# A change to a kernel

A Trainium2 kernel in raw Bass. Each change is traced through the code before it is run; then its result is given, and at the end why.

## The inputs

The reference program's inputs, by name, type and shape:

~~~text
x: float32 [128, 64, 128]
ctx_1024: float32 [128, 64, 128]
mask_Bx1xS2_ik1: int32 [128, 1, 64]
L0_attn_norm_w: float32 [128]
L0_attn_w_in: float32 [4624, 128]
L0_attn_conv_w: float32 [256, 4]
L0_attn_conv_b: float32 [256]
L0_attn_A_log: float32 [16]
L0_attn_dt_bias: float32 [16]
L0_attn_D_skip: float32 [256]
L0_attn_w_out: float32 [128, 256]
L0_attn_w_write: float32 [128, 128]
L0_attn_w_read: float32 [128, 128]
L0_attn_decay: float32 []
L0_xattn_Wq: float32 [128, 128]
L0_xattn_bq: float32 [128]
L0_xattn_Wk: float32 [128, 128]
L0_xattn_bk: float32 [128]
L0_xattn_Wv: float32 [128, 128]
L0_xattn_bv: float32 [128]
L0_xattn_Wo: float32 [128, 128]
L0_xattn_bo: float32 [128]
L0_xattn_g0: float32 [128]
L0_xattn_beta0: float32 [128]
L0_ffn_w1: float32 [512, 128]
L0_ffn_conv_w: float32 [512, 1, 3]
L0_ffn_conv_b: float32 [512]
L0_ffn_w2: float32 [128, 512]
~~~

## The kernel

This version passes the check below. Parts that the changes do not touch are left out, as marked.

~~~python
import concourse.bass as bass
from concourse import mybir
from contextlib import ExitStack
import numpy as np
F32 = mybir.dt.float32
BF16 = mybir.dt.bfloat16
F32R = mybir.dt.float32r
I32 = mybir.dt.int32
ALU = mybir.AluOpType
ACT = mybir.ActivationFunctionType
AX = mybir.AxisListType
D = 128
L = 64
SEQS = 128
GS = 8
T = 4
GT = GS * L
NG = SEQS // GS
H = 16
E = 16
HH = H // 2
JJ = 2
K_CONV = 4
FF = 512
FB = FF // 128
# ... lines 26 to 30 left out
MASKED = -1.0e30
LOOP_FROM, LOOP_TO = 4, 14
V_MOVES = H
MAGIC = 12582912.0
# ... lines 35 to 38 left out
        self.sem, self.per = sem, per_group
    def at(self, group, events):
        value = group * self.per + events
        return max(value, 0) if isinstance(value, int) else value
class Chain:
    def __init__(self, sem, per_group):
        self.sem, self.per, self.k = sem, per_group, 0
    def link(self, eng, group, ins):
        self.k = self.k % self.per + 1
        ins.then_inc(self.sem, 1)
        eng.wait_ge(self.sem, group * self.per + self.k)
A_XT, A_DT, A_VAL, A_GATE, A_VT, A_USES = 1, 2, (3, 4), (5, 6), 7, 8
C_K, C_VW, C_OUT, C_ST, C_VV, C_ACC, C_X1, C_Q, C_SC, C_EW, C_O = range(1, 12)
C_USES = C_O
D_XQ, D_H, D_U, D_QT, D_Y, D_USES = 1, 2, (6, 7, 10, 12), (8, 9, 13, 14), (11, 15), 15
def active(group):
    return not isinstance(group, int) or 0 <= group < NG
def build(nc, x, ctx_t, mask, norm_w, wb, wc, w_val, w_gate, w_dt, conv_w, conv_b, d_skip, a_log, dt_bias,
          w_out, w_write, w_read, decay, wq, bq, wk, bk, wv_t, bv, wo, bo, g0, beta0,
          w1_t, f_conv_w, f_conv_b, w2_t, ident,
          mask_lhs, mask_rhs, dec_lhs, dec_rhs, dec_sel, scan_keep, mem_exp, mem_mask, out):
    ctx = ExitStack()
    with ctx:
        def sb(name, shape, dt=F32):
            return ctx.enter_context(nc.sbuf_tensor(name, shape, dt))
        def pb(name):
            return ctx.enter_context(nc.psum_tensor(name, [128, 512], F32))
# ... lines 66 to 72 stand in the diff
        wvg_lo = sb("wvg_lo", [128, 2 * JJ, 128], F32R)
        wdt = sb("wdt", [128, DT_ROWS])
        cw = sb("cw", [128, JJ, K_CONV])
        cb = sb("cb", [128, JJ])
        dsk = sb("dsk", [128, JJ])
        neg_a = sb("neg_a", [DT_ROWS, 1])
        dtb = sb("dtb", [DT_ROWS, 1])
        keep = sb("keep", [DT_ROWS, GT])
        wout = sb("wout", [128, JJ, 128])
# ... lines 82 to 91 left out
        w1 = sb("w1", [128, FF], F32R)
# ... lines 93 to 117 left out
        v_bd = [sb(f"v_bd{i}", [128, GS, HH, 2 * E]) for i in range(2)]
        gT = [sb(f"gT{i}", [128, JJ, GT]) for i in range(2)]
        P = sb("P", [128, 2, H, HALF * L])
        decL = sb("decL", [128, GS, 128], BF16)
        decR = sb("decR", [128, HH, GS, L], BF16)
        selL = sb("selL", [128, 128], BF16)
        negR = sb("negR", [128, HH * L], BF16)
        sel = sb("sel", [DT_ROWS, HH + 2])
        Lm = sb("Lm", [128, 2, 512])
        ML = sb("ML", [128, 2, 512])
        yd = sb("yd", [128, JJ, HALF * L])
# ... lines 129 to 137 stand in the diff
        kT = sb("kT", [128, GT])
        vw = sb("vw", [128, T, 128])
        r1 = sb("r1", [128, T, 128])
        st_c = sb("st_c", [128, T, 6])
        mv_c = sb("mv_c", [128, T, 2])
        ve_c = sb("ve_c", [128, T])
        rs_c = sb("rs_c", [128, T])
        x1 = sb("x1", [128, T, 128])
        x1T = vv[:, :, :].rearrange("p t d -> p (t d)")
        qT = sb("qT", [128, GT])
        sc = sb("sc", [128, T, L])
        mx = sb("mx", [128, T])
# ... lines 150 to 152 left out
        o = sb("o", [128, T, 128])
        x2 = [sb(f"x2_{i}", [128, T, 128]) for i in range(2)]
        am = sb("am", [128, T])
        qs = sb("qs", [128, T])
        xq_hi = sb("xq_hi", [128, GT], F32R)
        xq_lo = sb("xq_lo", [128, GT], F32R)
        fa = sb("fa", [128, 2, GS, L])
        u = sb("u", [128, FB, GT])
        um = sb("um", [128, T])
# ... lines 162 to 168 stand in the diff
        mv_d = sb("mv_d", [128, T, 2])
        ve_d = sb("ve_d", [128, T])
        rs_d = sb("rs_d", [128, T])
        x3 = sb("x3", [128, T, 128])
        pP = [pb("pP0"), pb("pP1")]
        pA, pDec, pM, pY, pC, pD = (pb(n) for n in ("pA", "pDec", "pM", "pY", "pC", "pD"))
        s_head = sem("head_weights_loaded")
        s_w = sem("weights_loaded")
        s_later = sem("later_weights_loaded")
# ... lines 178 to 181 left out
        def sig(name, per):
            return Signal(sem(name), per)
# ... lines 184 to 202 left out
        dec_ready = sig("dec_ready", 2)
        p_mm = sig("p_mm", H)
        p_copied = sig("p_copied", H)
        dec_mm = sig("dec_mm", UNITS)
        L_ready = sig("L_ready", UNITS)
        m_mm = sig("m_mm", UNITS)
        ML_ready = sig("ML_ready", UNITS)
        y_mm = sig("y_mm", UNITS)
        yd_ready = sig("yd_ready", 2)
# ... lines 212 to 226 stand in the diff
        o2_ready = sig("o2_ready", 1)
        xq_ready = sig("xq_ready", 1)
        xq_hi_ready = sig("xq_hi_ready", 1)
        d_mm = sig("d_mm", D_USES)
        d_read = sig("d_read", D_USES)
        f_base = sig("f_base", FB)
        f_tanh = sig("f_tanh", FB)
        u_most_ready = sig("u_most_ready", FB - 1)
# ... lines 235 to 248 stand in the diff
        ch_u = Chain(sem("ch_u"), FB - 1)
        ch_o = Chain(sem("ch_o"), 1)
        ch_exp = Chain(sem("ch_exp"), 1)
        wb_s = P[:, 0, 0:8, :].rearrange("p a b -> p (a b)").rearrange("p (h d) -> p h d", d=128)
        wc_s = P[:, 1, 0:8, :].rearrange("p a b -> p (a b)").rearrange("p (h d) -> p h d", d=128)
        w_write_s, w_read_s, wvt_s, wo_s = (u[:, 0, 128 * k:128 * k + 128] for k in range(4))
        bv_s, decay_s, a_log_s = u[:, 1, 0:1], u[:, 1, 1:2], u[0:DT_ROWS, 1, 2:3]
        wvg = fa[:, 1, :, :].rearrange("p a b -> p (a b)").rearrange("p (k d) -> p k d", d=128)
# ... lines 257 to 264 left out
        loads = [
            (id_f[:, :], ident), (nw[:, :], norm_w), (wvg[:, 0:JJ, :], w_val), (wvg[:, JJ:2 * JJ, :], w_gate),
            (wdt[:, :], w_dt), (dtb[:, :], dt_bias), (a_log_s, a_log), (cw[:, :, :], conv_w),
            (cb[:, :], conv_b), (keep[:, :], scan_keep), (mask_lhs_s, mask_lhs), (mask_rhs_s, mask_rhs),
            (dec_lhs_s, dec_lhs), (dec_rhs_s, dec_rhs), (sel[:, :], dec_sel), (dsk[:, :], d_skip),
        ]
        later_loads = [
            (decay_s, rows(decay)), (w_write_s, w_write), (w_read_s, w_read), (wvt_s, wv_t), (wo_s, wo),
            (bv_s, bv), (w1_f, w1_t), (w2_f, w2_t), (mem_exp_s, mem_exp), (mem_mask_s, mem_mask),
# ... lines 274 to 279 stand in the diff
        POOL_SETUP, ACT_FIRST, ACT_SETUP, PE_SETUP = 10, 5, 9, 5
        DVE_FIRST, DVE_MIDDLE, DVE_SETUP = 7, 12, 29
        block = ctx.enter_context(nc.Block())
        def iterations(eng, body, weights_ready=None):
            for g in range(-1, LOOP_FROM):
                body(g, g % 2)
                if g == -1 and weights_ready:
                    weights_ready()
# ... lines 288 to 294 left out
        def flat(ap):
            return ap.rearrange("p a b -> p (a b)")
        def seqs(ap):
            return ap.rearrange("p (s l) -> p s l", l=L)
        def tiles(ap):
            return ap.rearrange("p (t d) -> p t d", d=128)
        def each_tile(row):
            return row.unsqueeze(1).broadcast_to([128, T, 128])
        @block.sync
        def _(sp):
            def load_x(n):
                if active(n):
                    sp.wait_ge(xs_ready.sem, xs_ready.at(n - 1, 1))
# ... lines 308 to 317 stand in the diff
                    sp.dma_start(ctxT[:, :], ctx_t[c]).then_inc(ctx_loaded.sem, 16)
            def move_v(n, par):
                if active(n):
                    for jj in range(JJ):
                        sp.wait_ge(vT_ready.sem, vT_ready.at(n, jj + 1))
                        for q in range(4):
                            for h2 in range(2):
                                hh = 4 * jj + q
                                sp.dma_start(v_nat[E * hh:E * hh + E, :, h2, :],
                                             seqs(vT[par][32 * q + E * h2:32 * q + E * h2 + E, jj, :]))\
                                  .then_inc(v_nat_ready.sem, 16)
            def store(d):
                if active(d):
                    sp.wait_ge(x3_ready.sem, x3_ready.at(d, 1))
                    sp.dma_start(out[d], x3[:, :, :]).then_inc(stored.sem, 16)
            sp.dma_start(wb_s, wb).then_inc(s_head, 16)
            load_x(0)
            for dst, src in loads[ON_ACT:]:
                sp.dma_start(dst, src).then_inc(s_w, 16)
            load_x(1)
            for dst, src in later_loads[ON_ACT:]:
                sp.dma_start(dst, src).then_inc(s_later, 16)
# ... lines 340 to 345 left out
            iterations(sp, body)
            sp.wait_ge(stored.sem, stored.at(NG - 1, 16))
        @block.gpsimd
        def _(pool):
# ... lines 350 to 360 left out
            def softplus_sum(n):
                pool.wait_ge(ln_ready.sem, ln_ready.at(n, 1))
                pool.tensor_tensor(z_dt[:, :], z_dt[:, :], sp_dt[:, :], ALU.add).then_inc(sp_ready.sem, 1)
            def cum_rest(n):
                pool.wait_ge(cum_hi_ready.sem, cum_hi_ready.at(n, 1))
                pool.tensor_tensor(cum[:, :], cum[:, :], cum3_f, ALU.subtract).then_inc(cum_rest_ready.sem, 1)
            def gate_y(g, par, half):
                if active(g):
# ... lines 369 to 372 left out
                    pool.tensor_tensor(Yg[:, :, lo:lo + HALF * L], yd[:, :, :],
                                       gT[par][:, :, lo:lo + HALF * L], ALU.mult)\
                        .then_inc(Yg_ready.sem, 1)
            def silu(chain, group, v, pre):
                chain.link(pool, group, pool.tensor_tensor(v, v, pre, ALU.mult))
                return pool.tensor_tensor(v, v, pre, ALU.add)
            def value_silu(n, par, jj):
                pool.wait_ge(val_tanh.sem, val_tanh.at(n, jj + 1))
                silu(ch_v, n, vT[par][:, jj, :], flat(conv[:, :, :])).then_inc(vT_ready.sem, 1)
            def ffn_silu(d, c):
                pool.wait_ge(f_tanh.sem, f_tanh.at(d, c + 1))
                silu(ch_u, d, u[:, c, :], flat(fa[:, c % 2, :, :])).then_inc(u_most_ready.sem, 1)
# ... lines 385 to 387 left out
            def x1_shifted(c):
                pool.wait_ge(x1_ready.sem, x1_ready.at(c, 1))
                pool.tensor_tensor(r1[:, :, :], x1[:, :, :], each_tile(beta_b[:, :]), ALU.add)\
                    .then_inc(x1b_ready.sem, 1)
            def attention_added(c):
                pool.wait_ge(on_ready.sem, on_ready.at(c, 1))
                ch_o.link(pool, c, pool.tensor_tensor(o[:, :, :], o[:, :, :], each_tile(g0_b[:, :]), ALU.mult))
                pool.wait_ge(x1b_ready.sem, x1b_ready.at(c, 1))
                pool.tensor_tensor(o[:, :, :], o[:, :, :], r1[:, :, :], ALU.add).then_inc(o2_ready.sem, 1)
# ... lines 397 to 408 left out
            pool.tensor_copy(decL[MASK_ROWS, :, :], mask_lhs_s.unsqueeze(1).broadcast_to([32, GS, 128]))\
# ... lines 410 to 442 left out
        def _(act):
# ... lines 444 to 448 left out
            for b in range(4):
                act.wait_ge(s_pe0, b + 1)
                act.activation(flat(G_hi[:, 4 * b:4 * b + 4, :]), pP[b % 2][:, :], ACT.Copy)\
# ... lines 452 to 455 left out
            def copy_p(n, half, pair):
                if not active(n):
                    return
                k = HH * half + pair
# ... lines 460 to 462 left out
                act.activation(flat(P[:, half, 2 * pair:2 * pair + 2, :]), pP[k % 2][:, :], ACT.Copy)\
# ... lines 464 to 468 left out
            def conv_bias(n, jj):
                act.wait_ge(a_mm.sem, a_mm.at(n, A_VAL[jj]))
                act.wait_ge(vT_ready.sem, vT_ready.at(n, jj))
                act.activation(conv[:, :, :], seqs(pA[:, :]), ACT.Identity,
                               bias=cb[:, jj:jj + 1], scale=cw[:, jj, K_CONV - 1:K_CONV])\
                   .then_inc(conv_base.sem, 1)
            def value_tanh(n, par, jj):
# ... lines 476 to 478 left out
                act.activation(vT[par][:, jj, :], flat(conv[:, :, :]), ACT.Tanh, scale=0.5)\
                   .then_inc(val_tanh.sem, 1)
            def norm_weight(n, par):
                act.wait_ge(a_mm.sem, a_mm.at(n, A_XT))
                act.wait_ge(m_mm.sem, m_mm.at(n - 2, UNITS))
                act.activation(xn_hi[par][:, :], pA[:, :], ACT.Copy, scale=nw[:, 0:1])
                act.activation(flat(xnT[par][:, :, :]), pA[:, :], ACT.Copy, scale=nw[:, 0:1])\
                   .then_inc(a_read.sem, 1)
            def rms_apply(n):
# ... lines 488 to 491 left out
                for t in range(T):
                    last = act.activation(xs[:, t, :], x_in[:, t, :], ACT.Copy, scale=rstd_a[:, t:t + 1])
                last.then_inc(xs_ready.sem, 1)
            def softplus_parts(n):
                act.wait_ge(a_mm.sem, a_mm.at(n, A_DT))
                act.wait_ge(cum_ready.sem, cum_ready.at(n - 1, 1))
                act.activation(z_dt[:, :], pA[0:DT_ROWS, :], ACT.Relu, bias=dtb[:, 0:1])
                act.activation(na_dt[:, :], pA[0:DT_ROWS, :], ACT.Abs, bias=dtb[:, 0:1]).then_inc(a_read.sem, 1)
            def softplus_log(n):
                act.wait_ge(a_read.sem, a_read.at(n, A_DT))
                ch_exp.link(act, n, act.activation(na_dt[:, :], na_dt[:, :], ACT.Exp, scale=-1.0))
                act.activation(sp_dt[:, :], na_dt[:, :], ACT.Ln, bias=1.0).then_inc(ln_ready.sem, 1)
# ... lines 504 to 507 left out
            def place_v(n, par, half):
                act.wait_ge(a_mm.sem, a_mm.at(n, A_VT + half))
                act.wait_ge(y_mm.sem, y_mm.at(n - 2, UNITS))
                for h2 in range(2):
                    rows_h2 = slice(64 * h2, 64 * h2 + 64)
                    last = act.activation(
                        v_bd[par][rows_h2, HALF * half:HALF * half + HALF, :, E * h2:E * h2 + E],
                        pA[rows_h2, :].rearrange("p (s h e) -> p s h e", s=HALF, h=HH), ACT.Copy)
                last.then_inc(a_read.sem, 1)
            def cum_high(n):
                act.wait_ge(run_ready.sem, run_ready.at(n, 1))
                act.wait_ge(dec_ready.sem, dec_ready.at(n - 1, 2))
                act.activation(cum[:, :], run_dt[:, :], ACT.Copy, scale=neg_a[:, 0:1])
                act.activation(cum3_f, run_dt[:, :], ACT.Copy, scale=neg_a[:, 0:1]).then_inc(cum_hi_ready.sem, 1)
            def cum_middle(n):
                act.wait_ge(cum_rest_ready.sem, cum_rest_ready.at(n, 1))
                act.activation(cum3_f[32:64], cum[32:64, :], ACT.Copy)
                act.activation(cum3_f[64:DT_ROWS], cum[64:DT_ROWS, :], ACT.Copy).then_inc(cum_mid_ready.sem, 1)
            def copy_xq_hi(d):
                act.wait_ge(d_mm.sem, d_mm.at(d, D_XQ))
                act.activation(xq_hi[:, :], pD[:, :], ACT.Copy).then_inc(xq_hi_ready.sem, 1)
            def ffn_bias(d, c):
                act.wait_ge(d_mm.sem, d_mm.at(d, D_H + c))
                if c >= 2:
                    act.wait_ge(u_most_ready.sem, u_most_ready.at(d, c - 1))
                act.activation(fa[:, c % 2, :, :], seqs(pD[:, :]), ACT.Identity,
                               bias=fcb[:, c:c + 1], scale=fcw[:, c, 1:2]).then_inc(f_base.sem, 1)
            def ffn_tanh(d, c):
                act.wait_ge(d_read.sem, d_read.at(d, D_H + c))
                act.activation(u[:, c, :], flat(fa[:, c % 2, :, :]), ACT.Tanh, scale=0.5)\
# ... lines 538 to 545 stand in the diff
                act.activation(qa[:, t % 2, :], qa[:, t % 2, :], ACT.Copy, scale=us[:, t:t + 1], bias=MAGIC)\
                   .then_inc(rounded.sem, 1)
            def copy_qT(d, t):
# ... lines 549 to 561 stand in the diff
                    last = act.activation(ew[mine, :, mine], sc[mine, :, :], ACT.Exp)
                last.then_inc(ew_ready.sem, 1)
            rms_apply(0)
            act.wait_ge(s_dve0, DVE_FIRST)
            def memory_mask():
                act.activation(decR[MASK_ROWS, :, :, :].rearrange("p h s l -> p (h s) l"),
                               mask_rhs_s.unsqueeze(1).broadcast_to([32, HH * GS, L]), ACT.Copy)\
                   .then_inc(s_act0, 1)
                act.wait_ge(s_later, LATER_LOADED)
                act.activation(e_decay, decay_s, ACT.Exp, scale=-1.0).then_inc(s_act0, 1)
                act.wait_ge(s_act0, ACT_FIRST + 2)
                act.activation(ln1p, e_decay, ACT.Ln, bias=1.0).then_inc(s_act0, 1)
# ... lines 574 to 577 left out
            def body(g, par):
                n, c, d, e = g + 1, g - 1, g - 2, g - 3
                A, B, C, Df, De = (active(k) for k in (n, g, c, d, e))
                for s in range(UNITS):
# ... lines 582 to 588 left out
                    if Df and s == 5:
# ... lines 590 to 593 left out
                    if Df:
# ... lines 595 to 602 left out
                    if C:
                        if s == 0:
                            copy_c(c, C_K, kT[:, :], pC[:, :], ACT.Identity, bias=bk_s[:, 0:1])
                        if s == 1:
                            copy_c(c, C_OUT, outT[:, 0:GT], pC[:, :])
                        if s == 2:
                            copy_c(c, C_VV, flat(vv[:, :, :]), pC[:, :])
                        if s == 4:
                            copy_c(c, C_X1, x1T, pC[:, :])
                        if s == 6:
                            copy_c(c, C_EW, flat(ewT[:, :, :]), pC[:, :])
                    if Df:
# ... lines 615 to 625 left out
                    if Df and s in (2, 3):
                        ffn_tanh(d, 2 * s - 4)
                    copy_p(pn, half, pair + 1)
                    if Df and s in (6, 7):
                        quant_hidden(d, s - 4)
                    if Df:
# ... lines 632 to 644 left out
                    if C:
                        if s == 0:
                            copy_c(c, C_VW, flat(vw[:, :, :]), pC[:, :])
                        if s == 4:
                            copy_c(c, C_Q, qT[:, :], pC[:, :], ACT.Identity, bias=bq_s[:, 0:1],
# ... lines 650 to 652 left out
                    if Df and s in (2, 3):
# ... lines 654 to 664 left out
        def _(dve):
            def stats(chain, group, src, st, mv):
                for t in range(T):
                    last = dve.bn_stats(st[:, t, :], src[:, t, :])
                chain.link(dve, group, last)
# ... lines 670 to 672 left out
                chain.link(dve, group, last)
            def rms_stats(n):
# ... lines 675 to 678 left out
                ch_z.link(dve, n, dve.tensor_tensor(ms_a[:, :], mv_a[:, :, 0], mv_a[:, :, 0], ALU.mult))
                dve.scalar_tensor_tensor(ms_a[:, :], ms_a[:, :], RMS_EPS, mv_a[:, :, 1], ALU.add, ALU.add)\
# ... lines 681 to 684 left out
            def step0(ins):
                done[0] += 1
                ins.then_inc(s_dve0, 1)
                dve.wait_ge(s_dve0, done[0])
            step0(dve.tensor_copy(flat(wvg_hi[:, :, :]), flat(wvg[:, :, :])))
            step0(dve.tensor_tensor(flat(wvg_lo[:, :, :]), flat(wvg[:, :, :]),
                                    flat(wvg_hi[:, :, :]).bitcast(F32), ALU.subtract))
            for b in range(4):
                dve.wait_ge(s_act0, b + 1)
                four = slice(4 * b, 4 * b + 4)
                step0(dve.tensor_tensor(flat(G_lo[:, four, :]), pP[b % 2][:, :],
                                        flat(G_hi[:, four, :]).bitcast(F32), ALU.subtract))
            dve.wait_ge(s_act0, ACT_FIRST)
            step0(dve.tensor_scalar(neg_a[:, :], neg_a[:, :], -1.0, None, ALU.mult))
            assert done[0] == DVE_FIRST
            dve.wait_ge(s_pool0, POOL_SETUP)
            def weight_sums():
                dve.wait_ge(s_later, LATER_LOADED)
                dve.wait_ge(s_act0, ACT_FIRST + 3)
                step0(dve.tensor_scalar(log_gamma, ln1p, -1.0, None, ALU.mult))
                step0(dve.memset(ones, 1.0))
                step0(dve.tensor_scalar(bv_cols, ones, bv_s, None, ALU.mult))
                step0(dve.tensor_reduce(ws[:, 0:1], w1_f, AX.X, ALU.add, apply_absolute_value=True))
# ... lines 708 to 715 stand in the diff
                dve.wait_ge(s_pe0, PE_SETUP)
                step0(dve.tensor_scalar(wmem[:, :], pC[:, 0:128], 0.5, None, ALU.mult))
                step0(dve.tensor_copy(wvo[:, :], pC[:, 128:256]))
                step0(dve.tensor_tensor(bo_b[:, :], pC[:, 256:384], bo_b[:, :], ALU.add))
                step0(dve.tensor_scalar(w_mean, pC[:, 384:386], 1.0 / (FF * D), 1e-5, ALU.mult, ALU.max))
                step0(dve.reciprocal(w_scale, w_mean))
                for k, w, dst in ((0, w1_f, w1[:, :]), (1, w2_f, w2[:, :, :].rearrange("p c n -> p (c n)"))):
                    step0(dve.tensor_scalar(w, w, ws[:, 2 + k:3 + k], MAGIC, ALU.mult, ALU.add))
                    step0(dve.tensor_scalar(w, w, MAGIC, 1.0, ALU.subtract, ALU.min))
                    step0(dve.tensor_scalar(dst, w, -1.0, None, ALU.max))
                step0(dve.tensor_scalar(flat(fcw[:, :, :]), flat(fcw[:, :, :]), ws[:, 0:1], None, ALU.mult))
                step0(dve.tensor_scalar(w2_dequant, ws[:, 1:2], 0.5, None, ALU.mult))
                assert done[0] == DVE_SETUP, done[0]
            def normalise(dst, src, mv, rs):
                for t in range(T):
                    last = dve.tensor_scalar(dst[:, t, :], src[:, t, :], mv[:, t, 0:1], rs[:, t:t + 1],
                                             ALU.subtract, ALU.mult)
                return last
            def split_xn(n, par):
                xn = flat(xnT[par][:, :, :])
                dve.wait_ge(a_read.sem, a_read.at(n, A_XT))
                dve.tensor_tensor(xn_lo[par][:, :], xn, xn_hi[par][:, :].bitcast(F32), ALU.subtract)\
                   .then_inc(xn_split.sem, 1)
            def conv_taps(n, jj):
                dve.wait_ge(conv_base.sem, conv_base.at(n, jj + 1))
                for back in range(1, K_CONV):
                    late = conv[:, :, back:]
                    ins = dve.scalar_tensor_tensor(
                        late, seqs(pA[:, :])[:, :, 0:L - back],
                        cw[:, jj, K_CONV - 1 - back:K_CONV - back], late, ALU.mult, ALU.add)
                    if back < K_CONV - 1:
                        ch_a.link(dve, n, ins)
                ins.then_inc(a_read.sem, 1)
            def running_sum(n):
                dve.wait_ge(sp_ready.sem, sp_ready.at(n, 1))
                dve.wait_ge(cum_hi_ready.sem, cum_hi_ready.at(n - 1, 1))
                dve.tensor_tensor_scan(run_dt[:, :], keep[:, :], z_dt[:, :], 0.0, ALU.mult, ALU.add)\
                   .then_inc(run_ready.sem, 1)
            def gate_silu(n, par, jj):
                dve.wait_ge(gate_tanh.sem, gate_tanh.at(n, jj + 1))
                dve.scalar_tensor_tensor(gT[par][:, jj, :], gT[par][:, jj, :], 1.0, pA[:, :], ALU.add, ALU.mult)\
                   .then_inc(a_read.sem, 1)
            def cum_low(n):
                low = slice(64, DT_ROWS)
                dve.wait_ge(cum_mid_ready.sem, cum_mid_ready.at(n, 1))
                dve.tensor_tensor(cum3_f[low], cum[low, :], cum3_f[low], ALU.subtract)\
                   .then_inc(cum_ready.sem, 1)
            def place_decay(n, half):
# ... lines 764 to 768 left out
                for hh in range(HH):
                    dve.tensor_scalar(decR[0:DT_ROWS, hh, mine, :], cum3[:, mine, :], sel[:, hh:hh + 1], None, ALU.mult)
                for h2 in range(2):
                    last = dve.tensor_scalar(decL[0:DT_ROWS, mine, L * h2:L * h2 + L], cum3[:, mine, :],
                                             sel[:, HH + h2:HH + h2 + 1], None, ALU.mult)
                last.then_inc(dec_ready.sem, 1)
            def decayed(g, s):
# ... lines 776 to 778 left out
                dve.tensor_tensor(ML[:, s % 2, :], pM[:, :], Lm[:, s % 2, :], ALU.mult)\
                   .then_inc(ML_ready.sem, 1)
            def add_skip(g, par, half):
                if not active(g):
                    return
                dve.wait_ge(y_mm.sem, y_mm.at(g, HALF * (half + 1)))
                dve.wait_ge(Yg_ready.sem, Yg_ready.at(g, half))
                w = HALF * L
                for jj in range(JJ):
                    last = dve.scalar_tensor_tensor(yd[:, jj, :], vT[par][:, jj, w * half:w * half + w],
                                                    dsk[:, jj:jj + 1], pY[:, w * jj:w * jj + w],
# ... lines 790 to 799 stand in the diff
                   .then_inc(c_read.sem, 1)
            def first_norm(c):
                dve.wait_ge(c_mm.sem, c_mm.at(c, C_ACC))
                dve.wait_ge(res_loaded.sem, res_loaded.at(c, 16))
                dve.wait_ge(o2_ready.sem, o2_ready.at(c - 1, 1))
                dve.scalar_tensor_tensor(flat(r1[:, :, :]), flat(x_res[:, :, :]), 2.0, pC[:, :],
                                         ALU.mult, ALU.add).then_inc(c_read.sem, 1)
                dve.wait_ge(c_read.sem, c_read.at(c, C_ACC))
                stats(ch_c, c, r1, st_c, mv_c)
                dve.tensor_scalar(ve_c[:, :], mv_c[:, :, 1], LN_EPS, None, ALU.add).then_inc(ve_ready.sem, 1)
# ... lines 810 to 825 stand in the diff
                ch_c.link(dve, c, dve.reciprocal(sw[:, :], sw[:, :]))
            def second_norm(c):
                dve.wait_ge(c_mm.sem, c_mm.at(c, C_O))
                dve.wait_ge(d_mm.sem, d_mm.at(c - 1, D_XQ))
                for t in range(T):
                    last = dve.scalar_tensor_tensor(o[:, t, :], pC[:, 128 * t:128 * t + 128], sw[:, t:t + 1],
                                                    bo_b[:, :], ALU.mult, ALU.add)
                last.then_inc(c_read.sem, 1)
                dve.wait_ge(c_read.sem, c_read.at(c, C_O))
                stats(ch_c, c, o, st_c, mv_c)
                dve.tensor_scalar(ve_c[:, :], mv_c[:, :, 1], LN_EPS, None, ALU.add).then_inc(ve_ready.sem, 1)
# ... lines 837 to 839 left out
            def third_norm(c):
                dve.wait_ge(o2_ready.sem, o2_ready.at(c, 1))
                stats(ch_c, c, o, st_c, mv_c)
                dve.tensor_scalar(ve_c[:, :], mv_c[:, :, 1], LN_EPS, None, ALU.add).then_inc(ve_ready.sem, 1)
            def third_apply(c, par):
                dve.wait_ge(rs_ready.sem, rs_ready.at(c, 3))
                ch_c.link(dve, c, normalise(x2[par], o, mv_c, rs_c))
            def quantise(c, par):
                ch_c.link(dve, c, dve.tensor_reduce(am[:, :], x2[par][:, :, :], AX.X, ALU.max,
                                                    apply_absolute_value=True))
                ch_c.link(dve, c, dve.tensor_scalar(am[:, :], am[:, :], 1e-5, 1.0 / 127.0, ALU.max, ALU.mult))
                ch_c.link(dve, c, dve.reciprocal(qs[:, :], am[:, :]))
                for t in range(T):
                    last = dve.tensor_scalar(o[:, t, :], x2[par][:, t, :], qs[:, t:t + 1], MAGIC,
                                             ALU.mult, ALU.add)
                ch_c.link(dve, c, last)
                for t in range(T):
                    last = dve.tensor_scalar(o[:, t, :], o[:, t, :], MAGIC, am[:, t:t + 1],
                                             ALU.subtract, ALU.mult)
                last.then_inc(xq_ready.sem, 1)
            def xq_low(d):
                dve.wait_ge(xq_hi_ready.sem, xq_hi_ready.at(d, 1))
                dve.tensor_tensor(xq_lo[:, :], pD[:, :], xq_hi[:, :].bitcast(F32), ALU.subtract)\
                   .then_inc(d_read.sem, 1)
            def ffn_taps(d, c):
                dve.wait_ge(f_base.sem, f_base.at(d, c + 1))
                h, acc = seqs(pD[:, :]), fa[:, c % 2, :, :]
                ch_d.link(dve, d, dve.scalar_tensor_tensor(acc[:, :, 1:], h[:, :, 0:L - 1], fcw[:, c, 0:1],
                                                           acc[:, :, 1:], ALU.mult, ALU.add))
                dve.scalar_tensor_tensor(acc[:, :, 0:L - 1], h[:, :, 1:], fcw[:, c, 2:3],
                                         acc[:, :, 0:L - 1], ALU.mult, ALU.add).then_inc(d_read.sem, 1)
            def ffn_silu(d, c):
                dve.wait_ge(f_tanh.sem, f_tanh.at(d, c + 1))
                dve.scalar_tensor_tensor(u[:, c, :], u[:, c, :], 1.0, flat(fa[:, c % 2, :, :]),
                                         ALU.add, ALU.mult).then_inc(u_last_ready.sem, 1)
            def hidden_scale(d, t):
                dve.wait_ge(d_read.sem, d_read.at(d, D_U[t]))
                ch_d.link(dve, d, dve.tensor_reduce(um[:, t:t + 1], qa[:, t % 2, :], AX.X, ALU.max,
                                                    apply_absolute_value=True))
# ... lines 879 to 890 stand in the diff
                dve.wait_ge(d_mm.sem, d_mm.at(d, D_Y[pair]))
                for k in range(2):
                    t = 2 * pair + k
                    last = dve.scalar_tensor_tensor(r3[:, t, :], pD[:, 128 * k:128 * k + 128], um[:, t:t + 1],
                                                    x2[par][:, t, :], ALU.mult, ALU.add)
                last.then_inc(d_read.sem, 1)
            def last_norm(d):
                dve.wait_ge(d_read.sem, d_read.at(d, D_USES))
                stats(ch_l, d, r3, st_d, mv_d)
                dve.tensor_scalar(ve_d[:, :], mv_d[:, :, 1], LN_EPS, None, ALU.add).then_inc(ve3_ready.sem, 1)
# ... lines 901 to 904 left out
            def body(g, par):
                n, c, d, e = g + 1, g - 1, g - 2, g - 3
                A, B, C, Df, De = (active(k) for k in (n, g, c, d, e))
# ... lines 908 to 913 left out
                if Df:
# ... lines 915 to 921 left out
                if Df:
                    third_apply(d, par)
                multiply_decay(1)
                if Df:
# ... lines 926 to 928 left out
                if Df:
# ... lines 930 to 935 left out
                if Df:
# ... lines 937 to 939 left out
                if Df:
                    ffn_taps(d, 1)
                multiply_decay(3)
                if Df:
# ... lines 944 to 946 left out
                if Df:
                    ffn_taps(d, 3)
                if Df:
                    ffn_silu(d, 3)
                if C:
                    first_apply(c)
                if A:
                    running_sum(n)
                multiply_decay(4)
# ... lines 956 to 963 stand in the diff
                    hidden_scale(d, 1)
                if De:
                    last_norm(e)
# ... lines 967 to 976 stand in the diff
                multiply_decay(6)
                if C:
                    softmax_sum(c)
                if Df:
                    hidden_scale(d, 2)
# ... lines 982 to 988 stand in the diff
                place_decay(n, 0)
                multiply_decay(7)
                if Df:
# ... lines 992 to 999 stand in the diff
        @block.tensor
        def _(pe):
            pe.wait_ge(s_head, 32)
            for b in range(4):
                if b >= 2:
                    pe.wait_ge(s_dve0, 3 + b - 2)
                for k in range(4):
                    h = 4 * b + k
# ... lines 1008 to 1012 left out
            def weight_products():
# ... lines 1014 to 1016 left out
                pe.matmul(pC[:, 0:128], w_write_s, w_read_s, start=True, stop=True)
                pe.matmul(pC[:, 128:256], wvt_s, wo_s, start=True, stop=True)
                pe.matmul(pC[:, 256:384], bv_cols, wo_s, start=True, stop=True)
                pe.matmul(pC[:, 384:386], ones, ws[:, 0:2], start=True, stop=True).then_inc(s_pe0, 1)
# ... lines 1021 to 1025 left out
            def c_turn(c, use):
                pe.wait_ge(c_read.sem, c_read.at(c, use - 1))
# ... lines 1028 to 1033 left out
            def head_pair(n, par, half, pair):
                if not active(n):
                    return
                k = HH * half + pair
# ... lines 1038 to 1053 left out
            def scores(g, par, s):
                if s % HALF == 0:
                    pe.wait_ge(p_copied.sem, p_copied.at(g, HH * (s // HALF + 1)))
                pe.wait_ge(ML_ready.sem, ML_ready.at(g, s))
                l0 = (s % HALF) * L
                for h2 in range(2):
                    last = pe.matmul(pM[64 * h2:64 * h2 + 64, :], xnT[par][:, s, :],
                                     P[:, s // HALF, HH * h2:HH * h2 + HH, l0:l0 + L], start=True, stop=True)
                last.then_inc(m_mm.sem, 1)
            def head_values(g, par, s):
# ... lines 1064 to 1069 left out
                for hh in range(HH):
# ... lines 1071 to 1075 left out
            def transpose4(bank, src, ident_t):
                for t in range(T):
                    last = pe.transpose(bank[:, 128 * t:128 * t + 128], src[:, t, :], ident_t)
                return last
            def x_transposed(n):
                pe.wait_ge(xs_ready.sem, xs_ready.at(n, 1))
                a_turn(n, A_XT)
                transpose4(pA, xs, id_f[:, :]).then_inc(a_mm.sem, 1)
# ... lines 1084 to 1089 left out
            def project_dt(n, par):
                a_turn(n, A_DT)
                pe.matmul(pA[0:DT_ROWS, :], wdt[:, :], flat(xnT[par][:, :, :]), start=True, stop=True)\
                  .then_inc(a_mm.sem, 1)
            def v_transposed(n, half):
                pe.wait_ge(v_nat_ready.sem, v_nat_ready.at(n, 16 * V_MOVES))
                a_turn(n, A_VT + half)
                for k in range(HALF):
                    s = HALF * half + k
                    last = pe.transpose(pA[:, 128 * k:128 * k + 128], flat(v_nat[:, s, :, :]), id_f[:, :])
                last.then_inc(a_mm.sem, 1)
            def output_projection(c):
                pe.wait_ge(Yg_ready.sem, Yg_ready.at(c, 2))
                c_turn(c, C_OUT)
                pe.matmul(pC[:, :], wout[:, 0, :], Yg[:, 0, :], start=True, stop=False)
                pe.matmul(pC[:, :], wout[:, 1, :], Yg[:, 1, :], start=False, stop=True).then_inc(c_mm.sem, 1)
            def out_tile(t, later=0):
                return outT[:, 128 * t + later:128 * t + 128 + later]
            def bank(b, t):
                return b[:, 128 * t:128 * t + 128]
            def memory_scores(c):
                c_turn(c, C_ST)
                for t in range(T):
                    last = pe.matmul(bank(pC, t), out_tile(t), out_tile(t), start=True, stop=True)
                last.then_inc(c_mm.sem, 1)
            def memory_values(c):
                c_turn(c, C_VV)
                for t in range(T):
                    last = pe.matmul(bank(pC, t), out_tile(t, 1), wmem[:, :], start=True, stop=True)
                last.then_inc(c_mm.sem, 1)
            def keys(c):
                pe.wait_ge(ctx_loaded.sem, ctx_loaded.at(c, 16))
                c_turn(c, C_K)
                pe.matmul(pC[:, :], wk_s[:, :], ctxT[:, :], start=True, stop=True).then_inc(c_mm.sem, 1)
            def memory_read(c):
                c_turn(c, C_ACC)
                for t in range(T):
                    pe.matmul(bank(pC, t), out_tile(t), id_f[:, :], start=True, stop=False)
                    last = pe.matmul(bank(pC, t), SM[:, t, :], vv[:, t, :], start=False, stop=True)
                last.then_inc(c_mm.sem, 1)
            def context_values(c):
                c_turn(c, C_VW)
                for t in range(T):
                    last = pe.matmul(bank(pC, t), ctxT[:, 128 * t:128 * t + 128], wvo[:, :],
                                     start=True, stop=True)
                last.then_inc(c_mm.sem, 1)
            def x1_transposed(c):
                pe.wait_ge(x1_ready.sem, x1_ready.at(c, 1))
                c_turn(c, C_X1)
                transpose4(pC, x1, id_f[:, :]).then_inc(c_mm.sem, 1)
            def queries(c):
                c_turn(c, C_Q)
# ... lines 1142 to 1151 stand in the diff
                c_turn(c, C_EW)
                transpose4(pC, ew, id_f[:, :]).then_inc(c_mm.sem, 1)
            def attend(c):
                c_turn(c, C_O)
                for t in range(T):
                    last = pe.matmul(bank(pC, t), ewT[:, t, :], vw[:, t, :], start=True, stop=True)
                last.then_inc(c_mm.sem, 1)
            def quantised_transposed(d):
                pe.wait_ge(xq_ready.sem, xq_ready.at(d, 1))
                d_turn(d, D_XQ)
                transpose4(pD, o, id_f[:, :]).then_inc(d_mm.sem, 1)
            def ffn_up(d, c):
                d_turn(d, D_H + c)
                w = w1[:, 128 * c:128 * c + 128]
                pe.matmul(pD[:, :], w, xq_hi[:, :], start=True, stop=False)
                pe.matmul(pD[:, :], w, xq_lo[:, :], start=False, stop=True).then_inc(d_mm.sem, 1)
            def hidden_transposed(d, t):
                pe.wait_ge(u_most_ready.sem, u_most_ready.at(d, FB - 1))
                pe.wait_ge(u_last_ready.sem, u_last_ready.at(d, 1))
                d_turn(d, D_U[t])
                for c in range(FB):
# ... lines 1173 to 1183 stand in the diff
                d_turn(d, D_Y[pair])
                for k in range(2):
                    for c in range(FB):
                        last = pe.matmul(bank(pD, k), qiT[:, k, c, :], w2[:, c, :],
                                         start=(c == 0), stop=(c == FB - 1))
                last.then_inc(d_mm.sem, 1)
            def body(g, par):
                n, c, d, e = g + 1, g - 1, g - 2, g - 3
                A, B, C, Df, De = (active(k) for k in (n, g, c, d, e))
                for s in range(UNITS):
# ... lines 1194 to 1204 left out
                    if Df:
# ... lines 1206 to 1242 left out
                    if Df:
# ... lines 1244 to 1269 left out
        for chain in (ch_z, ch_a, ch_c, ch_d, ch_l, ch_v, ch_u, ch_o, ch_exp):
            assert chain.k == chain.per
def layouts(inp):
# ... lines 1273 to 1287 left out
    later = np.zeros((L, HH, L), np.float32)
    for m in range(L):
        later[m, :, :m] = MASKED
    first, others = slice(0, L // 2), slice(L // 2, L)
    dec_lhs = np.zeros((128, 2 * L), np.float32)
    dec_rhs = np.zeros((128, HH, L), np.float32)
    dec_lhs[MASK_ROWS], dec_rhs[MASK_ROWS] = eye[first], later[others]
    dec_sel = np.zeros((DT_ROWS, HH + 2), np.float32)
    for k in range(PARTS):
        for h in range(H):
            row, h2, hh = 32 * k + h, h // HH, h % HH
            dec_lhs[row, L * h2:L * h2 + L] = 1.0
            dec_rhs[row, hh] = -1.0
            dec_sel[row, hh] = dec_sel[row, HH + h2] = 1.0
# ... lines 1302 to 1308 left out
    return {
        "x": a["x"].reshape(NG, T, 128, D).transpose(0, 2, 1, 3),
        "ctx_t": a["ctx_1024"].reshape(NG, GT, D).transpose(0, 2, 1),
        "mask": a["mask_Bx1xS2_ik1"].reshape(NG, T, 2, L).transpose(0, 2, 1, 3),
# ... lines 1313 to 1340 left out
        "w2_t": a[ffn + "w2"].T.reshape(FB, 128, D).transpose(1, 0, 2).reshape(128, FF),
# ... lines 1342 to 1344 left out
        "dec_lhs": dec_lhs,
        "dec_rhs": dec_rhs.reshape(128, HH * L),
# ... lines 1347 to 1365 left out
~~~

## The check

Each version is built for the chip and then run in the instruction-level simulator with its race detector on. The run must end, and the outputs must be finite and agree with the reference within bounds. A version can fail by a data race, a semaphore race, a deadlock, NaN or inf, wrong values, a read of memory that it has not written, or a refusal by the build. The simulator fills memory that was never written with NaN and refuses most reads of bytes that still belong to an earlier tile.

## Change 1, to the kernel above

~~~diff
--- before.py
+++ after.py
@@ -66,7 +66,6 @@
         def sem(name):
             return ctx.enter_context(nc.semaphore(name))
         id_f = sb("id_f", [128, 128])
-        id_b = sb("id_b", [128, 128], BF16)
         G_hi = sb("G_hi", [128, H, 128], F32R)
         G_lo = sb("G_lo", [128, H, 128], F32R)
         wvg_hi = sb("wvg_hi", [128, 2 * JJ, 128], F32R)
@@ -129,9 +128,10 @@
         Yg = sb("Yg", [128, JJ, GT])
         x_res = sb("x_res", [128, T, 128])
         ctxT = sb("ctxT", [128, GT])
-        m_in = sb("m_in", [128, T, L], I32)
-        m01 = sb("m01", [128, T, L], BF16)
-        mneg = sb("mneg", [128, T, L])
+        m_in = sb("m_in", [2, T, L], I32)
+        m_rows = sb("m_rows", [2, T * L], BF16)
+        halves_f = sb("halves_f", [2, 128])
+        halves = sb("halves", [2, 128], BF16)
         outT = sb("outT", [128, GT + 1])
         SM = sb("SM", [128, T, 128])
         vv = sb("vv", [128, T, 128])
@@ -162,7 +162,6 @@
         us = sb("us", [128, T])
         ud = sb("ud", [128, T])
         qa = fa[:, :, :, :].rearrange("p k s l -> p k (s l)")
-        qi = sb("qi", [128, 2, FF], BF16)
         qiT = sb("qiT", [128, 2, FB, 128], BF16)
         r3 = sb("r3", [128, T, 128])
         st_d = sb("st_d", [128, T, 6])
@@ -212,15 +211,14 @@
         Yg_ready = sig("Yg_ready", 2)
         res_loaded = sig("res_loaded", 16)
         ctx_loaded = sig("ctx_loaded", 16)
-        m_loaded = sig("m_loaded", 32)
-        m01_ready = sig("m01_ready", 1)
+        m_loaded = sig("m_loaded", 16)
+        m_ready = sig("m_ready", 1)
         c_mm = sig("c_mm", C_USES)
         c_read = sig("c_read", C_USES)
         ve_ready = sig("ve_ready", 3)
         rs_ready = sig("rs_ready", 3)
         x1_ready = sig("x1_ready", 1)
         x1b_ready = sig("x1b_ready", 1)
-        sc_ready = sig("sc_ready", 1)
         ew_ready = sig("ew_ready", 1)
         sum_ready = sig("sum_ready", 1)
         on_ready = sig("on_ready", 1)
@@ -235,14 +233,13 @@
         u_last_ready = sig("u_last_ready", 1)
         rounded = sig("rounded", T)
         us_ready = sig("us_ready", T)
-        qi_ready = sig("qi_ready", T)
         ve3_ready = sig("ve3_ready", 1)
         rs3_ready = sig("rs3_ready", 1)
         x3_ready = sig("x3_ready", 1)
         stored = sig("stored", 16)
         ch_z = Chain(sem("ch_z"), 3)
         ch_a = Chain(sem("ch_a"), 4)
-        ch_c = Chain(sem("ch_c"), 15)
+        ch_c = Chain(sem("ch_c"), 14)
         ch_d = Chain(sem("ch_d"), 14)
         ch_l = Chain(sem("ch_l"), 2)
         ch_v = Chain(sem("ch_v"), JJ)
@@ -274,6 +271,7 @@
             (wout[:, :, :], w_out), (wq_s[:, :], wq), (wk_s[:, :], wk), (bq_s[:, :], bq), (bk_s[:, :], bk),
             (bo_b[:, :], rows(bo)), (g0_b[:, :], rows(g0)), (beta_b[:, :], rows(beta0)),
             (fcw[:, :, :], f_conv_w), (fcb[:, :], f_conv_b),
+            (halves_f[0:1, :], dec_lhs[0:1, :]), (halves_f[1:2, :], dec_lhs[HH:HH + 1, :]),
         ]
         LOADED, LATER_LOADED = 16 * len(loads), 16 * len(later_loads)
         ON_ACT = 8
@@ -308,10 +306,8 @@
                     sp.dma_start(x_in[:, :, :], x[n]).then_inc(x_loaded.sem, 16)
             def load_c(c):
                 if active(c):
-                    sp.wait_ge(m01_ready.sem, m01_ready.at(c - 1, 1))
-                    for s in range(2):
-                        row = mask[c, s].unsqueeze(0).broadcast_to([64, T, L])
-                        sp.dma_start(m_in[64 * s:64 * s + 64, :, :], row).then_inc(m_loaded.sem, 16)
+                    sp.wait_ge(m_ready.sem, m_ready.at(c - 1, 1))
+                    sp.dma_start(m_in[:, :, :], mask[c]).then_inc(m_loaded.sem, 16)
                     sp.wait_ge(c_read.sem, c_read.at(c - 1, C_ACC))
                     sp.dma_start(x_res[:, :, :], x[c]).then_inc(res_loaded.sem, 16)
                     sp.wait_ge(c_mm.sem, c_mm.at(c - 1, C_VW))
@@ -538,8 +534,6 @@
                    .then_inc(f_tanh.sem, 1)
             def copy_uT(d, t):
                 act.wait_ge(d_mm.sem, d_mm.at(d, D_U[t]))
-                if t >= 2:
-                    act.wait_ge(qi_ready.sem, qi_ready.at(d, t - 1))
                 act.activation(qa[:, t % 2, :], pD[:, :], ACT.Copy).then_inc(d_read.sem, 1)
             def quant_hidden(d, t):
                 act.wait_ge(us_ready.sem, us_ready.at(d, t + 1))
@@ -549,13 +543,13 @@
                 act.wait_ge(d_mm.sem, d_mm.at(d, D_QT[t]))
                 if t >= 2:
                     act.wait_ge(d_mm.sem, d_mm.at(d, D_Y[0]))
-                act.activation(flat(qiT[:, t % 2, :, :]), pD[:, 0:256].bitcast(BF16), ACT.Copy)\
+                act.activation(flat(qiT[:, t % 2, :, :]), pD[:, :], ACT.Copy, bias=-MAGIC)\
                    .then_inc(d_read.sem, 1)
             def copy_c(c, use, dst, src, func=ACT.Copy, **kw):
                 act.wait_ge(c_mm.sem, c_mm.at(c, use))
                 act.activation(dst, src, func, **kw).then_inc(c_read.sem, 1)
             def attention_exp(c):
-                act.wait_ge(sc_ready.sem, sc_ready.at(c, 1))
+                act.wait_ge(c_read.sem, c_read.at(c, C_SC))
                 act.wait_ge(c_mm.sem, c_mm.at(c - 1, C_EW))
                 for s in range(2):
                     mine = slice(64 * s, 64 * s + 64)
@@ -708,8 +702,8 @@
                 step0(dve.tensor_reduce(ws[:, 1:2], w2_f, AX.X, ALU.add, apply_absolute_value=True))
                 assert done[0] == DVE_MIDDLE
             def weights():
+                step0(dve.tensor_copy(halves[:, :], halves_f[:, :]))
                 step0(dve.tensor_scalar(bq_s[:, :], bq_s[:, :], float(D) ** -0.5, None, ALU.mult))
-                step0(dve.tensor_copy(id_b[:, :], id_f[:, :]))
                 step0(dve.tensor_scalar(wout[:, :, :], wout[:, :, :], 0.25, None, ALU.mult))
                 dve.wait_ge(s_act0, ACT_SETUP)
                 step0(dve.tensor_tensor(mem[:, :], mem[:, :], mem_mask_s, ALU.mult))
@@ -790,10 +784,9 @@
                                                     ALU.mult, ALU.add)
                 last.then_inc(yd_ready.sem, 1)
             def mask_values(c):
-                dve.wait_ge(m_loaded.sem, m_loaded.at(c, 32))
-                dve.tensor_scalar(m01[:, :, :], m_in[:, :, :], 0.0, None, ALU.not_equal)
-                dve.tensor_scalar(mneg[:, :, :], m_in[:, :, :], 0.0, -1.0e9, ALU.is_equal, ALU.mult)\
-                   .then_inc(m01_ready.sem, 1)
+                dve.wait_ge(m_loaded.sem, m_loaded.at(c, 16))
+                dve.tensor_scalar(m_rows[:, :], flat(m_in[:, :, :]), 0.0, MASKED, ALU.is_equal, ALU.mult)\
+                   .then_inc(m_ready.sem, 1)
             def memory_decay(c):
                 dve.wait_ge(c_mm.sem, c_mm.at(c, C_ST))
                 dve.tensor_tensor(SM[:, :, :], tiles(pC[:, :]), each_tile(mem[:, :]), ALU.mult)\
@@ -810,16 +803,12 @@
             def first_apply(c):
                 dve.wait_ge(rs_ready.sem, rs_ready.at(c, 1))
                 normalise(x1, r1, mv_c, rs_c).then_inc(x1_ready.sem, 1)
-            def mask_scores(c):
+            def below_maximum(c):
                 dve.wait_ge(c_mm.sem, c_mm.at(c, C_SC))
-                dve.tensor_tensor(flat(sc[:, :, :]), pC[:, 0:T * L], flat(m01[:, :, :]), ALU.mult)\
-                   .then_inc(c_read.sem, 1)
-                dve.wait_ge(c_read.sem, c_read.at(c, C_SC))
-                ch_c.link(dve, c, dve.tensor_tensor(flat(sc[:, :, :]), flat(sc[:, :, :]), flat(mneg[:, :, :]),
-                                                    ALU.add))
-                ch_c.link(dve, c, dve.tensor_reduce(mx[:, :], sc[:, :, :], AX.X, ALU.max))
-                dve.tensor_tensor(sc[:, :, :], sc[:, :, :], mx[:, :].unsqueeze(2).broadcast_to([128, T, L]),
-                                  ALU.subtract).then_inc(sc_ready.sem, 1)
+                masked = seqs(pC[:, 0:T * L])
+                ch_c.link(dve, c, dve.tensor_reduce(mx[:, :], masked, AX.X, ALU.max))
+                dve.tensor_tensor(sc[:, :, :], masked, mx[:, :].unsqueeze(2).broadcast_to([128, T, L]),
+                                  ALU.subtract).then_inc(c_read.sem, 1)
             def softmax_sum(c):
                 dve.wait_ge(ew_ready.sem, ew_ready.at(c, 1))
                 ch_c.link(dve, c, dve.tensor_reduce(sw[:, :], ew[:, :, :], AX.X, ALU.add))
@@ -879,12 +868,6 @@
                 ch_d.link(dve, d, dve.tensor_scalar(ud[:, t:t + 1], um[:, t:t + 1], 2e-5, 1.0 / 127.0,
                                                     ALU.max, ALU.mult))
                 dve.reciprocal(us[:, t:t + 1], ud[:, t:t + 1]).then_inc(us_ready.sem, 1)
-            def hidden_int(d, t):
-                dve.wait_ge(rounded.sem, rounded.at(d, t + 1))
-                if t >= 2:
-                    dve.wait_ge(d_mm.sem, d_mm.at(d, D_QT[t - 2]))
-                dve.tensor_scalar(qi[:, t % 2, :], qa[:, t % 2, :], MAGIC, None, ALU.subtract)\
-                   .then_inc(qi_ready.sem, 1)
             def ffn_residual(d, par, pair):
                 mine = slice(2 * pair, 2 * pair + 2)
                 ch_d.link(dve, d, dve.tensor_scalar(um[:, mine], ud[:, mine], w2_dequant, None, ALU.mult))
@@ -956,8 +939,6 @@
                 if Df:
                     hidden_scale(d, 0)
                 add_skip(g, par, 0)
-                if Df:
-                    hidden_int(d, 0)
                 if A:
                     gate_silu(n, 1 - par, 0)
                 if Df:
@@ -967,10 +948,8 @@
                 if first(g):
                     weights()
                 multiply_decay(5)
-                if Df:
-                    hidden_int(d, 1)
                 if C:
-                    mask_scores(c)
+                    below_maximum(c)
                 if A:
                     gate_silu(n, 1 - par, 1)
                 rms_stats(g + 2)
@@ -982,7 +961,6 @@
                 if De:
                     last_apply(e)
                 if Df:
-                    hidden_int(d, 2)
                     ffn_residual(d, par, 0)
                 if A:
                     cum_low(n)
@@ -992,8 +970,6 @@
                     hidden_scale(d, 3)
                 if C:
                     second_norm(c)
-                if Df:
-                    hidden_int(d, 3)
                 if C:
                     second_apply(c)
             iterations(dve, body)
@@ -1142,10 +1118,12 @@
                 pe.matmul(pC[:, :], wq_s[:, :], x1T, start=True, stop=True).then_inc(c_mm.sem, 1)
             def attention_scores(c):
                 c_turn(c, C_SC)
+                pe.wait_ge(m_ready.sem, m_ready.at(c, 1))
+                pe.matmul(pC[:, 0:T * L], halves[:, :], m_rows[:, :], start=True, stop=False)
                 for s in range(GS):
                     part, t = s % 2, s // 2
                     last = pe.matmul(pC[64 * part:64 * part + 64, L * t:L * t + L], qT[:, L * s:L * s + L],
-                                     kT[:, L * s:L * s + L], start=True, stop=True)
+                                     kT[:, L * s:L * s + L], start=False, stop=(t == T - 1))
                 last.then_inc(c_mm.sem, 1)
             def weights_transposed(c):
                 pe.wait_ge(ew_ready.sem, ew_ready.at(c, 1))
@@ -1173,11 +1151,10 @@
                     last = pe.transpose(bank(pD, c), u[:, c, 128 * t:128 * t + 128], id_f[:, :])
                 last.then_inc(d_mm.sem, 1)
             def ints_transposed(d, t):
-                pe.wait_ge(qi_ready.sem, qi_ready.at(d, t + 1))
+                pe.wait_ge(rounded.sem, rounded.at(d, t + 1))
                 d_turn(d, D_QT[t])
-                half_bank = pD[:, 0:256].bitcast(BF16)
                 for c in range(FB):
-                    last = pe.transpose(bank(half_bank, c), qi[:, t % 2, 128 * c:128 * c + 128], id_b[:, :])
+                    last = pe.transpose(bank(pD, c), qa[:, t % 2, 128 * c:128 * c + 128], id_f[:, :])
                 last.then_inc(d_mm.sem, 1)
             def ffn_down(d, pair):
                 pe.wait_ge(d_read.sem, d_read.at(d, D_QT[2 * pair + 1]))
~~~

### Trace

1. The hunks, in order.
   - `id_b` is dropped. `m_in` shrinks to [2, T, L], `m_rows`, `halves_f` and `halves` are new, `m01`, `mneg` and `qi` go.
   - `m_loaded` goes from 32 to 16, `m01_ready` becomes `m_ready`, `sc_ready` and `qi_ready` go, `ch_c` goes from 15 to 14.
   - Two later loads fill `halves_f`. `load_c` issues one mask DMA.
   - ACT: `copy_uT` loses a wait, `copy_qT` reads fp32 `pD` with `bias=-MAGIC`, `attention_exp` waits on `c_read`.
   - DVE: `weights` swaps the `id_b` copy for a `halves` copy. `mask_values` writes `m_rows`, `below_maximum` replaces `mask_scores`, `hidden_int` goes.
   - PE: a K=2 mask matmul precedes the scores in `pC`, and `ints_transposed` transposes `qa` in fp32.

2. Contents of `halves`. `dec_lhs[row, L*h2:L*h2+L] = 1.0` with row = 32k+h. Row 0 (h=0, h2=0) has ones in columns 0..63; row 8 (h=8, h2=1) has ones in 64..127. The matmul therefore gives output partition p the value of `m_rows[p // 64]`. The other term is 0 times a finite -1e30, so no NaN arises.

3. Mask layout. `mask` is [NG, 2, T, L] from `reshape(NG, T, 2, L).transpose(0, 2, 1, 3)`, so `mask[c]` is [2, T, L], matching `m_in`. Sequence s has `part, t = s % 2, s // 2`; its score block lies at partitions 64*part and columns 64*t. Row `part`, columns 64*t.. of `m_rows` hold its key mask. For s=5 that is row 1, columns 128..191, which agrees.

4. Setup counts. `LATER_LOADED` is computed from `len(later_loads)`, so the two added 16s are counted; being last, they fall in the SP slice `later_loads[ON_ACT:]`. DVE's `weight_sums` waits for the full count before `weights` reads `halves_f`. One `step0` leaves and one enters, so `DVE_SETUP` stays 29. Another engine's waiter on the `s_dve0` values 13 or 14 would lie in omitted lines; `wout` keeps its place, with `bq_s` one later.

5. Is `halves` written before PE reads it? `weights` also writes `wmem`, which `memory_values(0)` needs before C_ACC. DVE's `first_norm(0)` and `first_apply(0)` come after that, and `x1_transposed(0)` waits for `x1_ready`. The scores come later still, so the completed copy is ordered ahead through `x1_ready`.

6. Can the new `pe.wait_ge(m_ready.sem, m_ready.at(c, 1))` deadlock? The call of `mask_values` is in omitted lines, but the printed part of DVE's body from `first_apply(c)` up to `below_maximum(c)` contains no call, and the earlier code needed it before `mask_scores`. It therefore precedes `first_apply(c)`, on which PE's C_X1, C_Q and C_SC already depend. No new cycle forms.

7. Reuse of the mask buffers. SP waits for `m_ready` of c-1 before refilling `m_in`; for c=0 the value is 0. One DMA gives 16, matching `m_loaded.at(c, 16)`. Before `mask_values(c)` overwrites `m_rows`, DVE has passed `below_maximum(c-1)`, which waited for `c_mm` at C_SC. The Trainium skill states that matmuls complete in program order, so the unsignalled mask matmul is finished too.

8. Accumulation in `pC`. The first matmul has M=128, `start=True`, columns 0..255. By the skill's account of written bits, it clears the bank over all four quadrants and sets bits on those columns. The eight score matmuls use `start=False` and add; no second start clears them. Is it a fault that only t=3 (s=6 and s=7) sets stop? The skill says the last flag has no observable effect on hardware, and each 64-partition half ends with a stop. How a simulator tracks unstopped columns is not stated there. K=2 and bf16 operands are legal, and `c_turn` frees the bank beforehand.

9. Values. Unmasked entries add zero. Masked ones become -1e30, since a score is far below its fp32 spacing. A fully masked row is constant, so subtracting the maximum gives 0 and uniform weights, as -1e9 did. Otherwise Exp yields 0.

10. `below_maximum`. `seqs(pC[:, 0:T * L])` is [128, 4, 64]. The reduce links before `mx` is read, and the subtraction has one PSUM input. `mask_scores` linked twice and this links once, giving 14. It increments `c_read` to 9; `attention_exp` waits for exactly that, and the tenth increment needs C_EW, which waits for `ew_ready`. No other increment can stand in.

11. The integer path. ACT leaves MAGIC + q in `qa` and signals `rounded`; PE waits for `rounded.at(d, t + 1)`. Both `qa` and `id_f` are fp32, and four 128-column transposes fill the 2 KiB bank. `copy_qT` subtracts MAGIC exactly in fp32; |q| up to 127 fits bf16. `ACT.Copy` with a numeric bias is already used by `quant_hidden`.

12. Removed wait in `copy_uT`: can t=2 overwrite `qa[:, 0]` before PE has read it? It waits for `d_mm` at `D_U[2]` = 10, while `ints_transposed(0)` is use 8. For t=3 the values are 12 against 9. In-order PE completion closes both. DVE's `hidden_scale` read came before `us_ready`, which ACT waited on.

13. Next group on the same bytes: `ffn_bias(d+1, 0)` writes `fa[:, 0]` after `d_mm.at(d+1, 2)`, beyond uses 13 and 14 of d. Slot 1 waits for 3. No printed path reaches these bytes early.

14. Removal of `hidden_int` on DVE. It carried waits on `rounded` and on `D_QT[t-2]`. The latter guarded only `qi`. For `us`, `hidden_scale(d+1, t)` waits for `d_read` from `copy_uT(d+1, t)`, which ACT issues after `quant_hidden(d, t)` and behind PE work that depends on `rounded`. `ud` is linked, and `ch_d` never counted `hidden_int`: 4 + 8 + 2 = 14.

15. Nothing printed fails. The riskiest new access is the PE read of `qa`, whose overwrite is closed by `act.wait_ge(d_mm.sem, d_mm.at(d, D_U[t]))`. The remaining doubt lies in stop tracking and in omitted uses of removed names. The forecast is a pass.

Verdict before the run: it passes the check (chance of passing: 86 in 100).

### Result

The version passed the check. It also gave the right result on a Trainium2 chip.

## Why change 1 passed

A near version deadlocked:

~~~text
DeadlockException: Deadlock detected!
simulate(): machine quiescent with 46 timeline(s) still parked — deadlock:
  core 0 I-1401: parked on SemWait { wait: SyncWait { sync_type: semaphore, id: 152, ant_name: Some("d_mm"), wait_mode: sem_ge_imm, wait_value: Some(12), wait_reg: None }, receive_overhead_ns: 8 }
  core 0 I-176: parked on SemWait { wait: SyncWait { sync_type: semaphore, id: 111, ant_name: Some("xs_ready"), wait_mode: sem_ge_imm, wait_value: Some(5), wait_reg: None }, receive_overhead_ns: 0 }
[cut]
~~~

From that version to this one:

~~~diff
--- before.py
+++ after.py
@@ -961,4 +961,5 @@
                 if De:
                     last_apply(e)
+                if Df:
                     ffn_residual(d, par, 0)
                 if A:
~~~

The version holds because the edit around the removed `hidden_int(d, 2)` left its guard in place: `ffn_residual(d, par, 0)` still stands under `if Df:`, not under the preceding `if De:`. The rule comes from the code: `n, c, d, e = g + 1, g - 1, g - 2, g - 3`, so Df is true when `g - 2` is a group and De when `g - 3` is.

The near version lacks that line, so the residual falls under `if De:`. At g = 2, d is 0 and e is -1, so the call for group 0 is skipped. It would have made `d_read` use 11, since `D_Y` is (11, 15). PE's use 12, the transposes of `D_U[3]`, likely waits for that read: the body of `d_turn` is left out, but `c_turn` waits for `use - 1`.

The message fits. I-1401 is parked on `d_mm` at 12, which with 15 uses per group is group 0's `D_U[3]`, the wait in `copy_uT(0, 3)`. The `xs_ready` wait for 5 is likely a consequence, with ACT stuck before it can scale group 4.

In the passing version `hidden_int` goes without taking any needed order with it. PE now waits on `rounded`, and `copy_uT` is held by `d_mm` at 10 and 12, past the transposes at 8 and 9. The run on the chip also gave the right result.

The trace in hindsight. The forecast was right. Steps 10 to 14 decided it: their recounts hold, with C_SC at 9, uses 10 and 12 against 8 and 9, and 4 + 8 + 2 = 14 links in `ch_d`. The gap is in step 14: it follows the waits of the removed `hidden_int` but does not test which `if` still covers `ffn_residual(d, par, 0)`, the very place where the near version broke. Step 4 left open a waiter on `s_dve0` in omitted lines and step 8 how unstopped columns are tracked. The pass settles both for this version, along with leftover uses of removed names. Step 6 inferred the place of `mask_values` from the printed order and the earlier code.

To carry over. When a call is removed from a guarded block in a software-pipelined body, check that each remaining call still sits under the guard of its own stage, and run the first trip where neighbouring guards differ, here g = 2.
